# A change to a kernel

A Trainium2 kernel in raw Bass. Each change is traced through the code before it is run; then its result is given, and at the end why.

## The inputs

From the reference program:

~~~python
kernel_name = 'mk_decoder_preln_d1_seqx_r8_4acd30'
~~~

The reference program's inputs, by name, type and shape:

~~~text
x: float32 [32, 56, 256]
ctx_2048: float32 [32, 1500, 256]
mask_BxS2_ik0: int32 [32, 1500]
L0_attn_gamma: float32 [256]
L0_attn_Wq: float32 [256, 2048]
L0_attn_Wkv: float32 [256, 256]
L0_attn_Wo: float32 [2048, 256]
L0_xattn_Wq: float32 [256, 256]
L0_xattn_bq: float32 [256]
L0_xattn_Wk: float32 [256, 256]
L0_xattn_bk: float32 [256]
L0_xattn_Wv: float32 [256, 256]
L0_xattn_bv: float32 [256]
L0_xattn_Wo: float32 [256, 256]
L0_xattn_bo: float32 [256]
L0_xattn_ln_gamma: float32 [256]
L0_xattn_ln_beta: float32 [256]
L0_xattn_residual_scale: float32 []
L0_ffn_gate_w: float32 [1024, 256]
L0_ffn_gate_b: float32 [1024]
L0_ffn_val_w: float32 [1024, 256]
L0_ffn_val_b: float32 [1024]
L0_ffn_out_w: float32 [256, 1024]
L0_ffn_out_b: float32 [256]
~~~

## The kernel

This version passes the check below. Parts that the changes do not touch are left out, as marked.

~~~python
from contextlib import ExitStack
import numpy as np
import concourse.bass as bass
from concourse import mybir
from concourse.alu_op_type import AluOpType as ALU
F32 = mybir.dt.float32
F32R = mybir.dt.float32r
BF16 = mybir.dt.bfloat16
I32 = mybir.dt.int32
ACT = mybir.ActivationFunctionType
X = mybir.AxisListType.X
P = 128
BATCH, S, D = 32, 56, 256
T_CTX = 1500
DC = D // P
ROWS = 2 * S
PAIRS = BATCH // 2
AH, DH = 16, 128
XH, HD = 16, 16
HG, HJ = 4, 4
# ... lines 21 to 30 stand in the diff
BC = T_CTX // CHUNK
BT = T_CTX // TILE
PC = 2 * BC
PT = 2 * BT
QW = DC * HE * S
NT = PT // 2
BN = BT // 2
GATES = (7, 8)
SWAP = [HD + n % HD for n in range(2 * HD)]
VW = 2 * HD
ROUND = 12582912.0
LIMIT_LO, LIMIT_HI = float(np.exp(-50.0)), float(np.exp(50.0))
def wait_apart(eng, sem, value, open_sem):
    if not isinstance(value, int):
        value = eng.to_reg(value)
    eng.wait_ge(open_sem, 1)
    eng.wait_ge(sem, value)
class Chain:
    def __init__(self, eng, sem, base=0):
        self.eng, self.sem, self.base, self.n = eng, sem, base, 0
    def inc(self, ins):
        self.n += 1
        ins.then_inc(self.sem, 1)
    def value(self):
        return self.base + self.n
    def wait(self):
        self.eng.wait_ge(self.sem, self.value())
    def __call__(self, ins):
        self.inc(ins)
        self.wait()
def block_a(nc, dram, keep):
    rows, queries, gate_q, val_q, out_q, w_scale = keep
    ctx = ExitStack()
    with ctx:
        def sb(name, shape, dt=F32):
            return ctx.enter_context(nc.sbuf_tensor(name, shape, dt))
        def sem(name):
            return ctx.enter_context(nc.semaphore(name))
        w_q = sb("w_q", [P, DC, AH * DH])
        w_kv = sb("w_kv", [P, DC, 2 * DH])
        w_o = sb("w_o", [P, AH, D])
        w_xq = sb("w_xq", [P, DC, D])
        b_xq = sb("b_xq", [P, DC])
# ... lines 74 to 129 stand in the diff
        masked_ready = sem("masked_ready")
        exp_ready = sem("exp_ready")
        probs_ready_a = sem("probs_ready_a")
        probs_turned = sem("probs_turned")
# ... lines 134 to 159 stand in the diff
                c = src.shape[0] // P
                sp.dma_start(w_raw[:, :].rearrange("p (c n) -> p c n", c=c), src.rearrange(how, p=P))\
                  .then_inc(raw_in[n], 16)
# ... lines 163 to 387 stand in the diff
    with ctx:
        def sb(name, shape, dt=F32):
            return ctx.enter_context(nc.sbuf_tensor(name, shape, dt))
        def sem(name):
            return ctx.enter_context(nc.semaphore(name))
        raw = [sb(f"raw{n}", [P, DC, CHUNK]) for n in range(3)]
        high = [sb(f"high{n}", [P, DC, CHUNK], F32R) for n in range(2)]
        low = [sb(f"low{n}", [P, DC, CHUNK], F32R) for n in range(2)]
        w_f = sb("w_f", [P, 2, DC, D])
# ... lines 397 to 405 left out
        exps = [sb(f"exps{n}", [TILE, 2, HR, QW]) for n in range(2)]
        sums = sb("sums_b", [P, 2, HG, S])
# ... lines 408 to 418 left out
        stats = sb("stats_b", [ROWS, 6])
        moments = sb("moments_b", [ROWS, 2])
        var_eps = sb("var_eps_b", [ROWS, 1])
        rstd = sb("rstd_b", [ROWS, 1])
        minus_half = sb("minus_half_b", [ROWS, 1])
# ... lines 424 to 426 left out
        xq = sb("xq", [ROWS, D], BF16)
# ... lines 428 to 438 left out
        score_ps = ctx.enter_context(nc.psum_tensor("score_ps", [P, HR, 512], F32))
        proj_ps = [ctx.enter_context(nc.psum_tensor(f"proj_ps{n}", [P, 512], F32)) for n in range(2)]
# ... lines 441 to 465 left out
        var_ready = sem("var_ready_b")
        rstd_ready = sem("rstd_ready_b")
        xq_ready = sem("xq_ready_b")
# ... lines 469 to 495 left out
        def _(sp):
# ... lines 497 to 499 left out
            sp.dma_start(w_f[:, 0, :, :], SMALL_B[0][1]).then_inc(small_b, 16)
            sp.dma_start(w_f[:, 1, :, :], SMALL_B[1][1]).then_inc(small_b, 16)
            sp.dma_start(mask_i[:, :, :], dram["mask"]).then_inc(mask_in, 16)
            for c in range(3):
                load(c, 0, c)
            for to, of in SMALL_B[2:]:
                sp.dma_start(to, of).then_inc(small_b, 16)
            sp.wait_ge(setup_p, 3)
            for to, of in HEADS_B:
                sp.dma_start(to, of).then_inc(small_b, 16)
            def store(p):
                sp.wait_ge(out_ready, p + 1)
                sp.dma_start(out[p * ROWS:(p + 1) * ROWS, :], y_out[:, :]).then_inc(out_stored, 16)
            def body(i, first, last):
                for c in range(PC):
                    if last and c >= 3:
                        break
                    sp.wait_ge(low_ready, DC * (PC * i + c + 1))
# ... lines 518 to 525 left out
            sp.wait_ge(out_stored, 16 * PAIRS)
        @block.gpsimd
        def _(pool):
            nc.gpsimd.memset(minus_half[:, :], -0.5).then_inc(setup_p, 1)
# ... lines 530 to 535 left out
            def split_low(x, ring, load_n, r):
                for k in range(DC):
                    pool.wait_ge(high_ready, DC * x + k + 1)
                    pool.wait_ge(ctx_in[ring], 16 * load_n)
                    nc.gpsimd.tensor_tensor(low[r][:, k, :], raw[ring][:, k, :], high[r][:, k, :].bitcast(F32),
                                            ALU.subtract).then_inc(low_ready, 1)
            def spread_queries(n, r):
                for k in range(DC):
                    nc.gpsimd.tensor_tensor(
                        spread[r][:, k, :, :],
                        queries[:, k, n * S:(n + 1) * S].unsqueeze(1).to_broadcast([P, HE, S]),
                        head_of[:, :].unsqueeze(2).to_broadcast([P, HE, S]), ALU.mult).then_inc(spread_ready, 1)
# ... lines 548 to 683 left out
                def quantise(k, src, dst):
                    chain(nc.vector.tensor_reduce(amax[:, k:k + 1], src, X, ALU.max, apply_absolute_value=True))
                    chain(nc.vector.tensor_scalar(amax[:, k:k + 1], amax[:, k:k + 1], 1e-5, None, ALU.max))
                    chain(nc.vector.reciprocal(quant[:, k:k + 1], amax[:, k:k + 1]))
                    chain(nc.vector.tensor_scalar(quant[:, k:k + 1], quant[:, k:k + 1], 127.0, None, ALU.mult))
                    chain(nc.vector.tensor_scalar(src, src, quant[:, k:k + 1], ROUND, ALU.mult, ALU.add))
                    for n in ((0, 1) if k == 0 else (2,)):
                        chain.inc(nc.vector.tensor_scalar(dequant[:, n:n + 1], amax[:, k:k + 1], 1.0 / 127.0,
                                                          w_scale[0:ROWS, n:n + 1], ALU.mult, ALU.mult))
                    nc.vector.tensor_scalar(dst, src, -ROUND, None, ALU.add).then_inc(xq_ready if k == 0 else hq_ready, 1)
# ... lines 694 to 773 left out
        def _(pe):
# ... lines 775 to 834 left out
            def side(p, n, ready, value):
                if n:
                    pe.wait_ge(side_read, SIDES * p + n)
                pe.wait_ge(ready, value)
# ... lines 839 to 845 left out
                def turn_rows():
                    side(p, 1, xq_ready, p + 1)
                    for c in range(DC):
                        ins = nc.tensor.transpose(side_ps[:, c * ROWS // 2:(c + 1) * ROWS // 2].bitcast(BF16),
                                                  xq[:, c * P:(c + 1) * P], ident_h[0:ROWS, 0:ROWS])
                    ins.then_inc(side_ready, 1)
# ... lines 852 to 899 left out
def build(nc, dram, out):
    ctx = ExitStack()
    with ctx:
        def sb(name, shape, dt=F32):
            return ctx.enter_context(nc.sbuf_tensor(name, shape, dt))
        keep = (sb("rows", [ROWS, PAIRS, D]), sb("queries", [P, DC, BATCH * S]), sb("gate_q", [P, DC, HID], BF16),
                sb("val_q", [P, DC, HID], BF16), sb("out_q", [P, HID // P, D], BF16), sb("w_scale", [P, 3]))
        block_a(nc, dram, keep)
        block_b(nc, dram, out, keep)
def constants():
    inv_freq = (1.0 / np.float32(10000.0) ** (np.arange(0, DH, 2, dtype=np.float32) / np.float32(DH))).astype(np.float32)
# ... lines 911 to 917 stand in the diff
        "c_cos": np.concatenate([cos, cos], 0),
        "c_sin": np.concatenate([-sin, sin], 0),
        "c_causal": np.where(np.arange(S)[None, :] > pos[:, None], np.float32(-3e38), np.float32(0)).astype(np.float32),
        "c_head_of": (row[:, None] // HD % HE == np.arange(HE)[None, :]).astype(np.float32),
    }
def kernel(x, ctx_2048, mask_BxS2_ik0, L0_attn_gamma, L0_attn_Wq, L0_attn_Wkv, L0_attn_Wo, L0_xattn_Wq, L0_xattn_bq,
           L0_xattn_Wk, L0_xattn_bk, L0_xattn_Wv, L0_xattn_bv, L0_xattn_Wo, L0_xattn_bo, L0_xattn_ln_gamma,
           L0_xattn_ln_beta, L0_xattn_residual_scale, L0_ffn_gate_w, L0_ffn_gate_b, L0_ffn_val_w, L0_ffn_val_b,
           L0_ffn_out_w, L0_ffn_out_b):
# ... lines 927 to 945 left out
    dram = {name: nc.dram_tensor(f"in_{name}", v.shape, mybir.dt.from_np(v.dtype), kind="ExternalInput").ap()
# ... lines 947 to 951 left out
~~~

## The check

Each version is built for the chip and then run in the instruction-level simulator with its race detector on. The run must end, and the outputs must be finite and agree with the reference within bounds. A version can fail by a data race, a semaphore race, a deadlock, NaN or inf, wrong values, a read of memory that it has not written, or a refusal by the build. The simulator fills memory that was never written with NaN and refuses most reads of bytes that still belong to an earlier tile.

## Change 1, to the kernel above

~~~diff
--- before.py
+++ after.py
@@ -21,10 +21,14 @@
 HR, HE = 4, 2
 HID = 4 * D
 EPS = 1e-5
-GROUP = 8
+GROUP = 4
 GROUPS = BATCH // GROUP
 GP = GROUP // 2
 GR = GROUP * S
+AU = AH // 2
+SP = 64
+RING = 3
+TOTALS = (3, 7, 11)
 TILE = 125
 CHUNK = 500
 CT = CHUNK // TILE
@@ -74,56 +78,65 @@
         gamma = sb("gamma", [P, DC])
         cos = sb("cos", [P, S])
         sin = sb("sin", [P, S])
-        causal = sb("causal", [ROWS, S])
+        causal = sb("causal", [P, S])
         ident = sb("ident_a", [P, P])
         ones = sb("ones_a", [P, P])
         w_raw = sb("w_raw", [P, DC * HID])
         w_sum = sb("w_sum", [P, 3])
         w_inv = sb("w_inv", [P, 3])
-        stats = sb("stats", [ROWS, GP, 6])
-        moments = sb("moments", [ROWS, GP, 2])
-        var_eps = sb("var_eps", [ROWS, GP])
-        rstd = sb("rstd", [ROWS, GP])
-        minus_half = sb("minus_half", [ROWS, GP])
+        stats = sb("stats", [ROWS, PAIRS, 6])
+        moments = sb("moments", [ROWS, PAIRS, 2])
+        var_eps = sb("var_eps", [ROWS, PAIRS])
+        rstd = sb("rstd", [ROWS, PAIRS])
+        stats2 = sb("stats2", [ROWS, PAIRS, 6])
+        moments2 = sb("moments2", [ROWS, PAIRS, 2])
+        var_eps2 = sb("var_eps2", [ROWS, PAIRS])
+        rstd2 = sb("rstd2", [ROWS, PAIRS])
+        minus_half = sb("minus_half", [ROWS, PAIRS])
         normed = [sb(f"normed{n}", [ROWS, GP, D]) for n in range(2)]
-        xnT = sb("xnT", [P, DC, GR])
-        swapped = sb("swapped", [P, 2, GR])
-        by_cos = sb("by_cos", [P, 2, GR])
-        by_sin = sb("by_sin", [P, 2, GR])
-        keyT = sb("keyT", [P, GR])
-        qT = sb("qT", [P, AH // 2, GROUP, 2, S])
-        values = sb("values", [S, GROUP, DH])
-        masked = sb("masked", [ROWS, 2, AH // 2, S])
-        maxima = sb("maxima", [ROWS, 2, AH // 2])
-        probs = sb("probs", [ROWS, 2, AH // 2, S])
-        sums = sb("sums", [ROWS, 2, AH // 2])
-        probsT = sb("probsT", [S, AH // 2 * ROWS])
-        outT = sb("outT", [P, AH, GR])
-        banks = [ctx.enter_context(nc.psum_tensor(f"a_bank{i}", [P, 512], F32)) for i in range(8)]
-        proj_ps = banks[0:2]
-        score_ps = banks[2:4]
-        turn_ps = banks[4:6]
-        out_ps = banks[6:8]
-        x_in = sem("x_in")
+        normed2 = sb("normed2", [ROWS, D])
+        xnT = [sb(f"xnT{n}", [P, DC, GROUP, SP]) for n in range(2)]
+        xn2T = sb("xn2T", [P, DC, ROWS])
+        swapped = [sb(f"swapped{n}", [P, 2 * GR]) for n in range(4)]
+        by_cos = [sb(f"by_cos{n}", [P, 2 * GR]) for n in range(2)]
+        by_sin = [sb(f"by_sin{n}", [P, 2 * GR]) for n in range(2)]
+        keyT = [sb(f"keyT{n}", [P, GROUP, S]) for n in range(2)]
+        values = [sb(f"values{n}", [P, GP, DH]) for n in range(2)]
+        qT = [sb(f"qT{n}", [P, AU, GROUP, 2, SP]) for n in range(2)]
+        masked = sb("masked", [P, AU, 2, S])
+        maxima = sb("maxima", [P, AU, 2])
+        probs = sb("probs", [P, AU, 2, SP])
+        sums = sb("sums", [P, AU, 2])
+        probsT = [sb(f"probsT{n}", [P, AU // 2, 2, S]) for n in range(2)]
+        outT = [sb(f"outT{n}", [P, AH, ROWS]) for n in range(2)]
+        unit_ps = [ctx.enter_context(nc.psum_tensor(f"unit_ps{n}", [P, 512], F32)) for n in range(RING)]
+        score_ps = ctx.enter_context(nc.psum_tensor("a_score_ps", [P, 2, 512], F32))
+        turn_ps = ctx.enter_context(nc.psum_tensor("turn_ps", [P, AU // 2, P], F32))
+        out_ps = ctx.enter_context(nc.psum_tensor("out_ps", [P, 2, 512], F32))
+        x_in = [sem(f"x_in{n}") for n in range(2)]
         small_in = sem("small_in")
         small2_in = sem("small2_in")
-        wq_in = sem("wq_in")
+        wkv_in = sem("wkv_in")
+        wq_in = [sem(f"wq_in{n}") for n in range(4)]
         wo_in = sem("wo_in")
         raw_in = [sem(f"raw_in{n}") for n in range(3)]
+        pads_set = sem("pads_set")
+        ones_set = sem("ones_set")
+        step_a = sem("step_a")
+        w_sums = sem("w_sums")
         raw_used = sem("raw_used")
-        ones_set = sem("ones_set")
-        w_sums = sem("w_sums")
-        w_total = sem("w_total")
-        step_a = sem("step_a")
         var_ready = sem("var_ready")
         rstd_ready = sem("rstd_ready")
         normed_ready = sem("normed_ready")
-        turned = sem("turned")
+        var2_ready = sem("var2_ready")
+        rstd2_ready = sem("rstd2_ready")
+        normed2_ready = sem("normed2_ready")
+        unit_filled = sem("unit_filled")
+        unit_free = [sem(f"unit_free{n}") for n in range(RING)]
         xnT_ready = sem("xnT_ready")
-        proj_ready = sem("proj_ready")
+        xn2T_ready = sem("xn2T_ready")
         swap_ready = sem("swap_ready")
         rot_ready = sem("rot_ready")
-        v_ps_ready = sem("v_ps_ready")
         v_ready = sem("v_ready")
         scores_done = sem("scores_done")
         scores_read = sem("scores_read")
@@ -134,26 +147,53 @@
         probsT_ready = sem("probsT_ready")
         pv_done = sem("pv_done")
         outT_ready = sem("outT_ready")
-        y_done = sem("y_done")
-        y_read = sem("y_read")
-        xq_done = sem("xq_done")
         xq_ready = sem("xq_ready")
         SMALL = 5
         SMALL2 = 2
         W = [(dram["ffn_gate_wT"], "(c p) n -> p c n", gate_q), (dram["ffn_val_wT"], "(c p) n -> p c n", val_q),
              (dram["ffn_out_wT"], "(c p) n -> p c n", out_q)]
+        units = [("norm", 0), ("kv", 0)] + [("q", 0, u) for u in range(AU)] + [("norm", 1), ("kv", 1)]
+        for p in range(PAIRS):
+            g, j = divmod(p, GP)
+            more = [("q", g + 1, AU // 2 * j + k) for k in range(AU // 2)] if g + 1 < GROUPS else []
+            units += more[0:1]
+            if p >= 2:
+                units += [("xq", p - 2)]
+            if j and g + 2 < GROUPS:
+                units += [("norm", g + 2)]
+            units += more[1:2]
+            if p in TOTALS:
+                units += [("total", TOTALS.index(p))]
+            if p:
+                units += [("y", p - 1)]
+            units += more[2:4]
+            if p:
+                units += [("norm2", p - 1)]
+            if j and g + 2 < GROUPS:
+                units += [("kv", g + 2)]
+        units += [("xq", PAIRS - 2), ("y", PAIRS - 1), ("norm2", PAIRS - 1), ("xq", PAIRS - 1)]
+        UNIT = {name: n for n, name in enumerate(units)}
+        ROT = {name: n for n, name in enumerate([name for name in units if name[0] in ("kv", "q")])}
+        def bank(name):
+            return unit_ps[UNIT[name] % RING]
+        def free(name):
+            return unit_free[UNIT[name] % RING]
         block = ctx.enter_context(nc.Block())
         @block.sync
         def _(sp):
-            sp.dma_start(rows[:, :, :], dram["x"].rearrange("(n r) d -> r n d", r=ROWS)).then_inc(x_in, 16)
-            for to, of in ((ident, dram["c_ident"]), (cos, dram["c_cos"]), (sin, dram["c_sin"]),
-                           (causal, dram["c_causal"]), (gamma, dram["attn_gamma"])):
+            x = dram["x"].rearrange("(n r) d -> r n d", r=ROWS)
+            w = dram["attn_Wq"].rearrange("(c p) n -> p c n", p=P)
+            sp.dma_start(rows[:, 0:GP, :], x[:, 0:GP, :]).then_inc(x_in[0], 16)
+            for to, of in ((ident, dram["c_ident"]), (gamma, dram["attn_gamma"]), (cos, dram["c_cos"]), (sin, dram["c_sin"]),
+                           (causal, dram["c_causal"])):
                 sp.dma_start(to[:, :], of).then_inc(small_in, 16)
-            sp.dma_start(w_kv[:, :, :], dram["attn_Wkv"].rearrange("(c p) n -> p c n", p=P)).then_inc(wq_in, 16)
-            sp.dma_start(w_q[:, :, :], dram["attn_Wq"].rearrange("(c p) n -> p c n", p=P)).then_inc(wq_in, 16)
+            sp.dma_start(w_kv[:, :, :], dram["attn_Wkv"].rearrange("(c p) n -> p c n", p=P)).then_inc(wkv_in, 16)
+            for n in range(4):
+                sp.dma_start(w_q[:, :, 512 * n:512 * n + 512], w[:, :, 512 * n:512 * n + 512]).then_inc(wq_in[n], 16)
+            sp.dma_start(rows[:, GP:PAIRS, :], x[:, GP:PAIRS, :]).then_inc(x_in[1], 16)
+            sp.dma_start(w_o[:, :, :], dram["attn_Wo"].rearrange("(h p) n -> p h n", p=P)).then_inc(wo_in, 16)
             sp.dma_start(w_xq[:, :, :], dram["xattn_WqT"].rearrange("(c p) n -> p c n", p=P)).then_inc(small2_in, 16)
             sp.dma_start(b_xq[:, :], dram["xattn_bq"]).then_inc(small2_in, 16)
-            sp.dma_start(w_o[:, :, :], dram["attn_Wo"].rearrange("(h p) n -> p h n", p=P)).then_inc(wo_in, 16)
             for n, (src, how, _) in enumerate(W):
                 if n:
                     sp.wait_ge(raw_used, n)
@@ -163,225 +203,382 @@
         @block.gpsimd
         def _(pool):
             nc.gpsimd.memset(minus_half[:, :], -0.5).then_inc(ones_set, 1)
+            for n in range(2):
+                nc.gpsimd.memset(xnT[n][:, :, :, S:SP], 0.0).then_inc(pads_set, 1)
+            for n in range(2):
+                nc.gpsimd.memset(qT[n][:, :, :, :, S:SP], 0.0).then_inc(pads_set, 1)
+            nc.gpsimd.memset(probs[:, :, :, S:SP], 0.0).then_inc(pads_set, 1)
             nc.gpsimd.memset(ones[:, :], 1.0).then_inc(ones_set, 1)
             pool.wait_ge(ones_set, 2)
-            for n in range(2 * GROUPS):
+            for n, at in enumerate((slice(0, GP), slice(GP, PAIRS))):
                 pool.wait_ge(var_ready, n + 1)
-                nc.gpsimd.tensor_tensor(rstd[:, :], var_eps[:, :], minus_half[:, :], ALU.pow).then_inc(rstd_ready, 1)
+                nc.gpsimd.tensor_tensor(rstd[:, at], var_eps[:, at], minus_half[:, at], ALU.pow).then_inc(rstd_ready, 1)
+            for p in range(PAIRS):
+                pool.wait_ge(var2_ready, p + 1)
+                nc.gpsimd.tensor_tensor(rstd2[:, p:p + 1], var_eps2[:, p:p + 1], minus_half[:, p:p + 1], ALU.pow)\
+                  .then_inc(rstd2_ready, 1)
         @block.vector
         def _(dve):
             chain = Chain(dve, step_a)
-            for n, (src, _, dst) in enumerate(W):
-                dve.wait_ge(raw_in[n], 16)
-                nc.vector.tensor_reduce(w_sum[:, n:n + 1], w_raw[:, :], X, ALU.add, apply_absolute_value=True)\
-                  .then_inc(w_sums, 1)
-                dve.wait_ge(w_total, n + 1)
-                chain(nc.vector.tensor_scalar(w_scale[:, n:n + 1], turn_ps[0][:, n:n + 1], 1.0 / (D * HID), 1e-5,
-                                              ALU.mult, ALU.max))
-                chain(nc.vector.reciprocal(w_inv[:, n:n + 1], w_scale[:, n:n + 1]))
-                chain(nc.vector.tensor_scalar(w_raw[:, :], w_raw[:, :], w_inv[:, n:n + 1], ROUND, ALU.mult, ALU.add))
-                chain(nc.vector.tensor_scalar(w_raw[:, :], w_raw[:, :], -ROUND, -1.0, ALU.add, ALU.max))
-                nc.vector.tensor_scalar(dst[:, :, :].rearrange("p c n -> p (c n)"), w_raw[:, :], 1.0, None, ALU.min)\
-                  .then_inc(raw_used, 1)
-            dve.wait_ge(raw_used, 3)
-            base = chain.n
-            dve.wait_ge(x_in, 16)
-            dve.wait_ge(small_in, 16 * SMALL)
-            def norm(chain, g, extra, shift, which):
-                for p in range(GP):
-                    chain.inc(nc.vector.bn_stats(stats[:, p, :], rows[:, GP * g + p, :]))
-                wait_apart(dve, step_a, chain.value(), x_in)
-                for p in range(GP):
+            def norm_stats(first, last):
+                for p in range(first, last):
+                    chain.inc(nc.vector.bn_stats(stats[:, p, :], rows[:, p, :]))
+                chain.wait()
+                for p in range(first, last):
                     chain.inc(nc.vector.bn_aggr(moments[:, p, :], stats[:, p, :]))
                 chain.wait()
-                nc.vector.tensor_scalar(var_eps[:, :], moments[:, :, 1], extra, shift, ALU.mult, ALU.add)\
-                  .then_inc(var_ready, 1)
-                dve.wait_ge(rstd_ready, 2 * g + which + 1)
-                for p in range(GP):
-                    nc.vector.tensor_scalar(normed[which][:, p, :], rows[:, GP * g + p, :], moments[:, p, 0:1],
-                                            rstd[:, p:p + 1], ALU.subtract, ALU.mult).then_inc(normed_ready, 1)
-            cos8 = cos[:, :].unsqueeze(1).to_broadcast([P, GROUP, S])
-            sin8 = sin[:, :].unsqueeze(1).to_broadcast([P, GROUP, S])
-            def rotary(chain, g, r, dst):
-                dve.wait_ge(swap_ready, (AH + 1) * g + r + 1)
+                nc.vector.tensor_scalar(var_eps[:, first:last], moments[:, first:last, 1], 1.0 + EPS, EPS * EPS,
+                                        ALU.mult, ALU.add).then_inc(var_ready, 1)
+            def norm_rows(g):
+                dve.wait_ge(rstd_ready, 2 if g else 1)
+                for k in range(GP):
+                    p = GP * g + k
+                    nc.vector.tensor_scalar(normed[g % 2][:, k, :], rows[:, p, :], moments[:, p, 0:1], rstd[:, p:p + 1],
+                                            ALU.subtract, ALU.mult).then_inc(normed_ready, 1)
+            def rotary(name):
+                r, g = ROT[name], name[1]
+                w = GR if name[0] == "kv" else 2 * GR
+                n = w // S
+                def by_row(t):
+                    return t.rearrange("p (n s) -> p n s", s=S)
+                dve.wait_ge(unit_filled, UNIT[name] + 1)
+                chain.inc(nc.vector.tensor_tensor(by_row(by_cos[r % 2][:, 0:w]), by_row(bank(name)[:, 0:w]),
+                                                  cos[:, :].unsqueeze(1).to_broadcast([P, n, S]), ALU.mult))
+                dve.wait_ge(swap_ready, r + 1)
+                chain.inc(nc.vector.tensor_tensor(by_row(by_sin[r % 2][:, 0:w]), by_row(swapped[r % 4][:, 0:w]),
+                                                  sin[:, :].unsqueeze(1).to_broadcast([P, n, S]), ALU.mult))
+                chain.wait()
+                nc.vector.sem_inc(free(name), 1)
+                if name[0] == "kv":
+                    dst = keyT[g % 2][:, :, :].rearrange("p b s -> p (b s)")
+                    nc.vector.tensor_tensor(dst, by_cos[r % 2][:, 0:w], by_sin[r % 2][:, 0:w], ALU.add).then_inc(rot_ready, 1)
+                else:
+                    dst = qT[g % 2][:, name[2], :, :, 0:S].rearrange("p b h s -> p h b s")
+                    nc.vector.tensor_tensor(dst, by_cos[r % 2][:, :].rearrange("p (h b s) -> p h b s", h=2, s=S),
+                                            by_sin[r % 2][:, :].rearrange("p (h b s) -> p h b s", h=2, s=S),
+                                            ALU.add).then_inc(rot_ready, 1)
+            def less_max(p):
+                dve.wait_ge(scores_done, p + 1)
                 chain.inc(nc.vector.tensor_tensor(
-                    by_cos[:, r % 2, :].rearrange("p (b s) -> p b s", b=GROUP),
-                    proj_ps[r % 2][:, 0:GR].rearrange("p (b s) -> p b s", b=GROUP), cos8, ALU.mult))
-                chain.inc(nc.vector.tensor_tensor(
-                    by_sin[:, r % 2, :].rearrange("p (b s) -> p b s", b=GROUP),
-                    swapped[:, r % 2, :].rearrange("p (b s) -> p b s", b=GROUP), sin8, ALU.mult))
+                    masked[:, :, :, :].rearrange("p u b s -> p b u s"),
+                    score_ps[:, :, 0:AU * S].rearrange("p b (u s) -> p b u s", s=S),
+                    causal[:, :].unsqueeze(1).unsqueeze(1).to_broadcast([P, 2, AU, S]), ALU.add))
                 chain.wait()
-                nc.vector.tensor_tensor(dst, by_cos[:, r % 2, :].rearrange("p (b s) -> p b s", b=GROUP),
-                                        by_sin[:, r % 2, :].rearrange("p (b s) -> p b s", b=GROUP), ALU.add).then_inc(rot_ready, 1)
-            def less_max(chain, g, b):
-                dve.wait_ge(scores_done, GROUP * g + b + 1)
-                chain.inc(nc.vector.tensor_tensor(
-                    masked[:, b % 2, :, :], score_ps[b % 2][0:ROWS, 0:GR].rearrange("p (u s) -> p u s", s=S),
-                    causal[:, :].unsqueeze(1).to_broadcast([ROWS, AH // 2, S]), ALU.add))
-                chain.wait()
-                chain(nc.vector.tensor_reduce(maxima[:, b % 2, :], masked[:, b % 2, :, :], X, ALU.max))
-                nc.vector.tensor_tensor(masked[:, b % 2, :, :], masked[:, b % 2, :, :],
-                                        maxima[:, b % 2, :].unsqueeze(2).to_broadcast([ROWS, AH // 2, S]),
+                nc.vector.sem_inc(scores_read, 1)
+                chain(nc.vector.tensor_reduce(maxima[:, :, :], masked[:, :, :, :], X, ALU.max))
+                nc.vector.tensor_tensor(masked[:, :, :, :], masked[:, :, :, :],
+                                        maxima[:, :, :].unsqueeze(3).to_broadcast([P, AU, 2, S]),
                                         ALU.subtract).then_inc(masked_ready, 1)
-            def normalise(chain, g, b):
-                dve.wait_ge(exp_ready, GROUP * g + b + 1)
-                chain(nc.vector.tensor_reduce(sums[:, b % 2, :], probs[:, b % 2, :, :], X, ALU.add))
-                chain(nc.vector.reciprocal(sums[:, b % 2, :], sums[:, b % 2, :]))
-                nc.vector.tensor_tensor(probs[:, b % 2, :, :], probs[:, b % 2, :, :],
-                                        sums[:, b % 2, :].unsqueeze(2).to_broadcast([ROWS, AH // 2, S]),
+            def normalise(p):
+                dve.wait_ge(exp_ready, p + 1)
+                chain(nc.vector.tensor_reduce(sums[:, :, :], probs[:, :, :, 0:S], X, ALU.add))
+                chain(nc.vector.reciprocal(sums[:, :, :], sums[:, :, :]))
+                nc.vector.tensor_tensor(probs[:, :, :, 0:S], probs[:, :, :, 0:S],
+                                        sums[:, :, :].unsqueeze(3).to_broadcast([P, AU, 2, S]),
                                         ALU.mult).then_inc(probs_ready_a, 1)
-            def residual(chain, g, p):
-                dve.wait_ge(y_done, GP * g + p + 1)
-                nc.vector.tensor_tensor(rows[:, GP * g + p, :], proj_ps[p % 2][0:ROWS, 0:D],
-                                        rows[:, GP * g + p, :], ALU.add).then_inc(y_read, 1)
-            STEPS = 2 * 2 * GP + 2 * (AH + 1) + 4 * GROUP
-            for g in range(GROUPS):
-                chain = Chain(dve, step_a, g * STEPS + base)
-                norm(chain, g, 1.0 + EPS, EPS * EPS, 0)
-                rotary(chain, g, 0, keyT[:, :].rearrange("p (b s) -> p b s", b=GROUP))
-                for h in range(AH):
-                    rotary(chain, g, h + 1, qT[:, h // 2, :, h % 2, :])
-                less_max(chain, g, 0)
-                for b in range(GROUP):
-                    if b + 1 < GROUP:
-                        less_max(chain, g, b + 1)
-                    normalise(chain, g, b)
-                    if b % 2 == 0 and b >= 4:
-                        residual(chain, g, b // 2 - 2)
-                residual(chain, g, GP - 2)
-                residual(chain, g, GP - 1)
-                wait_apart(dve, y_read, GP * g + GP, x_in)
-                norm(chain, g, 1.0, EPS, 1)
-                assert chain.n == STEPS
+            def residual(p):
+                dve.wait_ge(unit_filled, UNIT[("y", p)] + 1)
+                chain(nc.vector.tensor_tensor(rows[:, p, :], bank(("y", p))[0:ROWS, 0:D], rows[:, p, :], ALU.add))
+                nc.vector.sem_inc(free(("y", p)), 2)
+                chain(nc.vector.bn_stats(stats2[:, p, :], rows[:, p, :]))
+                chain(nc.vector.bn_aggr(moments2[:, p, :], stats2[:, p, :]))
+                nc.vector.tensor_scalar(var_eps2[:, p:p + 1], moments2[:, p, 1:2], EPS, None, ALU.add).then_inc(var2_ready, 1)
+            def norm2_rows(p):
+                dve.wait_ge(rstd2_ready, p + 1)
+                nc.vector.tensor_scalar(normed2[:, :], rows[:, p, :], moments2[:, p, 0:1], rstd2[:, p:p + 1],
+                                        ALU.subtract, ALU.mult).then_inc(normed2_ready, 1)
+            def quantise(n, part):
+                if part == 0:
+                    dve.wait_ge(raw_in[n], 16)
+                    nc.vector.tensor_reduce(w_sum[:, n:n + 1], w_raw[:, :], X, ALU.add, apply_absolute_value=True)\
+                      .then_inc(w_sums, 1)
+                elif part == 1:
+                    name = ("total", n)
+                    dve.wait_ge(unit_filled, UNIT[name] + 1)
+                    chain(nc.vector.tensor_scalar(w_scale[:, n:n + 1], bank(name)[:, 0:1], 1.0 / (D * HID), 1e-5,
+                                                  ALU.mult, ALU.max))
+                    nc.vector.sem_inc(free(name), 2)
+                    chain(nc.vector.reciprocal(w_inv[:, n:n + 1], w_scale[:, n:n + 1]))
+                    chain.inc(nc.vector.tensor_scalar(w_raw[:, :], w_raw[:, :], w_inv[:, n:n + 1], ROUND, ALU.mult, ALU.add))
+                elif part == 2:
+                    chain.wait()
+                    chain(nc.vector.tensor_scalar(w_raw[:, :], w_raw[:, :], -ROUND, -1.0, ALU.add, ALU.max))
+                    nc.vector.tensor_scalar(W[n][2][:, :, :].rearrange("p c n -> p (c n)"), w_raw[:, :], 1.0, None, ALU.min)\
+                      .then_inc(raw_used, 1)
+            dve.wait_ge(x_in[0], 16)
+            norm_stats(0, GP)
+            norm_rows(0)
+            dve.wait_ge(small_in, 16 * SMALL)
+            dve.wait_ge(pads_set, 5)
+            rotary(("kv", 0))
+            dve.wait_ge(x_in[1], 16)
+            norm_stats(GP, PAIRS)
+            norm_rows(1)
+            for u in range(AU):
+                rotary(("q", 0, u))
+            rotary(("kv", 1))
+            for p in range(PAIRS):
+                g, j = divmod(p, GP)
+                more = [("q", g + 1, AU // 2 * j + k) for k in range(AU // 2)] if g + 1 < GROUPS else []
+                less_max(p)
+                for name in more[0:1]:
+                    rotary(name)
+                normalise(p)
+                for name in more[1:2]:
+                    rotary(name)
+                if j == 0 and g + 2 < GROUPS:
+                    norm_rows(g + 2)
+                for n in range(3):
+                    if p - TOTALS[n] in (-1, 1, 2):
+                        quantise(n, {-1: 0, 1: 1, 2: 2}[p - TOTALS[n]])
+                if p:
+                    residual(p - 1)
+                for name in more[2:3]:
+                    rotary(name)
+                if p:
+                    norm2_rows(p - 1)
+                for name in more[3:4]:
+                    rotary(name)
+                if j and g + 2 < GROUPS:
+                    rotary(("kv", g + 2))
+            residual(PAIRS - 1)
+            norm2_rows(PAIRS - 1)
         @block.scalar
         def _(act):
+            def normed_out(g):
+                name = ("norm", g)
+                act.wait_ge(unit_filled, UNIT[name] + 1)
+                for c in range(DC):
+                    nc.scalar.activation(xnT[g % 2][:, c, :, 0:S],
+                                         bank(name)[:, c * GR:(c + 1) * GR].rearrange("p (b s) -> p b s", s=S),
+                                         ACT.Copy, scale=gamma[:, c:c + 1]).then_inc(xnT_ready, 1)
+                act.wait_ge(xnT_ready, DC * (g + 1))
+                nc.scalar.sem_inc(free(name), 2)
+            def swap(name):
+                r = ROT[name]
+                w = GR if name[0] == "kv" else 2 * GR
+                act.wait_ge(unit_filled, UNIT[name] + 1)
+                if r >= 4:
+                    act.wait_ge(rot_ready, r - 3)
+                nc.scalar.copy(swapped[r % 4][0:64, 0:w], bank(name)[64:128, 0:w])
+                ins = nc.scalar.copy(swapped[r % 4][64:128, 0:w], bank(name)[0:64, 0:w])
+                ins.then_inc(swap_ready, 1)
+                if name[0] == "kv":
+                    g = name[1]
+                    nc.scalar.copy(values[g % 2][:, :, :].rearrange("p k n -> p (k n)"), bank(name)[:, D:2 * D])\
+                      .then_inc(v_ready, 1)
+                    act.wait_ge(v_ready, g + 1)
+                else:
+                    act.wait_ge(swap_ready, r + 1)
+                nc.scalar.sem_inc(free(name), 1)
+            def exps(p):
+                act.wait_ge(masked_ready, p + 1)
+                nc.scalar.activation(probs[:, :, :, 0:S], masked[:, :, :, :], ACT.Exp, scale=DH ** -0.5).then_inc(exp_ready, 1)
+            def probs_out(p, k):
+                act.wait_ge(probs_turned, 2 * p + k + 1)
+                nc.scalar.copy(probsT[k][:, :, :, :],
+                               turn_ps[:, :, :].rearrange("p u (h s) -> p u h s", h=2)[:, :, :, 0:S]).then_inc(probsT_ready, 1)
+            def out_half(p, k, b):
+                act.wait_ge(pv_done, 2 * p + k + 1)
+                ins = nc.scalar.copy(outT[p % 2][:, AU * k:AU * (k + 1), b * S:(b + 1) * S],
+                                     out_ps[:, b, 0:AU * S].rearrange("p (h s) -> p h s", s=S))
+                ins.then_inc(outT_ready, 1)
+            def normed2_out(p):
+                name = ("norm2", p)
+                act.wait_ge(unit_filled, UNIT[name] + 1)
+                nc.scalar.copy(xn2T[:, :, :].rearrange("p c s -> p (c s)"), bank(name)[:, 0:DC * ROWS]).then_inc(xn2T_ready, 1)
+                act.wait_ge(xn2T_ready, p + 1)
+                nc.scalar.sem_inc(free(name), 2)
+            def queries_out(p):
+                name = ("xq", p)
+                act.wait_ge(unit_filled, UNIT[name] + 1)
+                for n in range(DC):
+                    nc.scalar.activation(queries[:, n, p * ROWS:(p + 1) * ROWS], bank(name)[:, n * ROWS:(n + 1) * ROWS],
+                                         ACT.Identity, bias=b_xq[:, n:n + 1]).then_inc(xq_ready, 1)
+                act.wait_ge(xq_ready, DC * (p + 1))
+                nc.scalar.sem_inc(free(name), 2)
             act.wait_ge(small_in, 16 * SMALL)
+            act.wait_ge(pads_set, 5)
+            normed_out(0)
+            swap(("kv", 0))
+            for u in range(AU):
+                swap(("q", 0, u))
+            normed_out(1)
+            swap(("kv", 1))
             act.wait_ge(small2_in, 16 * SMALL2)
-            for g in range(GROUPS):
-                for c in range(DC):
-                    act.wait_ge(turned, 2 * DC * g + c + 1)
-                    nc.scalar.activation(xnT[:, c, :], turn_ps[c][:, 0:GR], ACT.Copy, scale=gamma[:, c:c + 1])\
-                      .then_inc(xnT_ready, 1)
-                for r in range(AH + 1):
-                    act.wait_ge(proj_ready, (AH + 1) * g + r + 1)
-                    nc.scalar.copy(swapped[0:64, r % 2, :], proj_ps[r % 2][64:128, 0:GR])
-                    nc.scalar.copy(swapped[64:128, r % 2, :], proj_ps[r % 2][0:64, 0:GR]).then_inc(swap_ready, 1)
-                    if r == 0:
-                        for k in range(2):
-                            act.wait_ge(v_ps_ready, 2 * g + k + 1)
-                            nc.scalar.copy(values[:, 4 * k:4 * k + 4, :].rearrange("p b n -> p (b n)"),
-                                           score_ps[k][0:S, :]).then_inc(v_ready, 1)
-                def exps(b):
-                    act.wait_ge(masked_ready, GROUP * g + b + 1)
-                    if b >= 2:
-                        act.wait_ge(probs_turned, GROUP * g + b - 1)
-                    nc.scalar.activation(probs[:, b % 2, :, :], masked[:, b % 2, :, :], ACT.Exp,
-                                         scale=DH ** -0.5).then_inc(exp_ready, 1)
-                exps(0)
-                for b in range(GROUP):
-                    if b + 1 < GROUP:
-                        exps(b + 1)
-                    act.wait_ge(probs_turned, GROUP * g + b + 1)
-                    for k in range(2):
-                        ins = nc.scalar.copy(probsT[:, k * GR:(k + 1) * GR], turn_ps[k][0:S, 0:GR])
-                    ins.then_inc(probsT_ready, 1)
-                    act.wait_ge(pv_done, GROUP * g + b + 1)
-                    for k in range(2):
-                        ins = nc.scalar.copy(outT[:, 8 * k:8 * k + 8, S * b:S * b + S],
-                                             out_ps[k][:, 0:GR].rearrange("p (h s) -> p h s", s=S))
-                    ins.then_inc(outT_ready, 1)
-                for c in range(DC):
-                    act.wait_ge(turned, 2 * DC * g + DC + c + 1)
-                    nc.scalar.copy(xnT[:, c, :], turn_ps[c][:, 0:GR]).then_inc(xnT_ready, 1)
-                for n in range(DC):
-                    act.wait_ge(xq_done, DC * g + n + 1)
-                    nc.scalar.activation(queries[:, n, g * GR:(g + 1) * GR], out_ps[n % 2][:, 0:GR], ACT.Identity,
-                                         bias=b_xq[:, n:n + 1]).then_inc(xq_ready, 1)
+            for p in range(PAIRS):
+                g, j = divmod(p, GP)
+                more = [("q", g + 1, AU // 2 * j + k) for k in range(AU // 2)] if g + 1 < GROUPS else []
+                for name in more[0:1]:
+                    swap(name)
+                if p >= 2:
+                    queries_out(p - 2)
+                exps(p)
+                if j and g + 2 < GROUPS:
+                    normed_out(g + 2)
+                for name in more[1:2]:
+                    swap(name)
+                probs_out(p, 0)
+                for name in more[2:3]:
+                    swap(name)
+                out_half(p, 0, 0)
+                probs_out(p, 1)
+                out_half(p, 0, 1)
+                for name in more[3:4]:
+                    swap(name)
+                out_half(p, 1, 0)
+                out_half(p, 1, 1)
+                if p:
+                    normed2_out(p - 1)
+                if j and g + 2 < GROUPS:
+                    swap(("kv", g + 2))
+            queries_out(PAIRS - 2)
+            normed2_out(PAIRS - 1)
+            queries_out(PAIRS - 1)
         @block.tensor
         def _(pe):
-            pe.wait_ge(ones_set, 2)
-            for n in range(3):
-                pe.wait_ge(w_sums, n + 1)
-                nc.tensor.matmul(turn_ps[0][:, n:n + 1], ones[:, :], w_sum[:, n:n + 1], start=True, stop=True)\
-                  .then_inc(w_total, 1)
-            pe.wait_ge(small_in, 16 * SMALL)
-            pe.wait_ge(wq_in, 32)
-            pe.wait_ge(wo_in, 16)
-            pe.wait_ge(small2_in, 16 * SMALL2)
-            for g in range(GROUPS):
-                def turn_rows(which):
+            def begin(name):
+                n = UNIT[name]
+                if n >= RING:
+                    pe.wait_ge(unit_free[n % RING], 2 * (n // RING))
+                return unit_ps[n % RING]
+            def norm_turn(g):
+                to = begin(("norm", g))
+                pe.wait_ge(normed_ready, GP * (g + 1))
+                for c in range(DC):
+                    for k in range(GP):
+                        at = c * GR + k * ROWS
+                        ins = nc.tensor.transpose(to[:, at:at + ROWS], normed[g % 2][:, k, c * P:(c + 1) * P],
+                                                  ident[0:ROWS, 0:ROWS])
+                ins.then_inc(unit_filled, 1)
+            def keys_values(g):
+                to = begin(("kv", g))
+                pe.wait_ge(xnT_ready, DC * (g + 1))
+                for c in range(DC):
+                    nc.tensor.matmul(to[:, 0:GR].rearrange("p (b s) -> p b s", s=S), w_kv[:, c, 0:DH],
+                                     xnT[g % 2][:, c, :, 0:S], start=(c == 0), stop=(c == DC - 1))
+                for k in range(GP):
                     for c in range(DC):
-                        for p in range(GP):
-                            if c == 0:
-                                pe.wait_ge(normed_ready, GP * (2 * g + which) + p + 1)
-                            ins = nc.tensor.transpose(turn_ps[c][:, p * ROWS:(p + 1) * ROWS],
-                                                      normed[which][:, p, c * P:(c + 1) * P], ident[0:ROWS, 0:ROWS])
-                        ins.then_inc(turned, 1)
-                turn_rows(0)
-                pe.wait_ge(xnT_ready, 2 * DC * g + DC)
-                for r in range(AH + 1):
-                    if r >= 2:
-                        pe.wait_ge(rot_ready, (AH + 1) * g + r - 1)
-                    w = w_kv[:, :, 0:DH] if r == 0 else w_q[:, :, (r - 1) * DH:r * DH]
+                        for b in range(2):
+                            ins = nc.tensor.matmul(to[SP * b:SP * b + SP, D + k * DH:D + (k + 1) * DH],
+                                                   xnT[g % 2][:, c, 2 * k + b, :], w_kv[:, c, DH:2 * DH],
+                                                   start=(c == 0), stop=(c == DC - 1), skip_group_check=True)
+                ins.then_inc(unit_filled, 1)
+            def heads_q(g, u):
+                to = begin(("q", g, u))
+                pe.wait_ge(xnT_ready, DC * (g + 1))
+                for h in range(2):
                     for c in range(DC):
-                        ins = nc.tensor.matmul(proj_ps[r % 2][:, 0:GR], w[:, c, :], xnT[:, c, :],
+                        at = (2 * u + h) * DH
+                        ins = nc.tensor.matmul(to[:, h * GR:(h + 1) * GR].rearrange("p (b s) -> p b s", s=S),
+                                               w_q[:, c, at:at + DH], xnT[g % 2][:, c, :, 0:S],
                                                start=(c == 0), stop=(c == DC - 1))
-                    ins.then_inc(proj_ready, 1)
-                    if r == 0:
-                        for b in range(GROUP):
-                            for c in range(DC):
-                                ins = nc.tensor.matmul(score_ps[b // 4][0:S, (b % 4) * DH:(b % 4 + 1) * DH],
-                                                       xnT[:, c, b * S:(b + 1) * S], w_kv[:, c, DH:2 * DH],
-                                                       start=(c == 0), stop=(c == DC - 1))
-                            if b % 4 == 3:
-                                ins.then_inc(v_ps_ready, 1)
-                pe.wait_ge(rot_ready, (AH + 1) * (g + 1))
-                pe.wait_ge(v_ready, 2 * g + 2)
-                def scores(b):
-                    if b >= 2:
-                        pe.wait_ge(masked_ready, GROUP * g + b - 1)
-                    for u in range(AH // 2):
-                        ins = nc.tensor.matmul(score_ps[b % 2][0:ROWS, u * S:(u + 1) * S],
-                                               qT[:, u, b, :, :].rearrange("p h s -> p (h s)"),
-                                               keyT[:, b * S:(b + 1) * S], start=True, stop=True)
-                    ins.then_inc(scores_done, 1)
-                def out_rows(p):
-                    pe.wait_ge(outT_ready, GROUP * g + 2 * p + 2)
-                    if p >= 2:
-                        pe.wait_ge(y_read, GP * g + p - 1)
-                    for h in range(AH):
-                        ins = nc.tensor.matmul(proj_ps[p % 2][0:ROWS, 0:D], outT[:, h, p * ROWS:(p + 1) * ROWS],
-                                               w_o[:, h, :], start=(h == 0), stop=(h == AH - 1))
-                    ins.then_inc(y_done, 1)
-                scores(0)
-                scores(1)
-                for b in range(GROUP):
-                    if b:
-                        pe.wait_ge(probsT_ready, GROUP * g + b)
-                    wait_apart(pe, probs_ready_a, GROUP * g + b + 1, wo_in)
-                    for u in range(AH // 2):
-                        ins = nc.tensor.transpose(turn_ps[u // 4][0:S, (u % 4) * ROWS:(u % 4 + 1) * ROWS],
-                                                  probs[:, b % 2, u, :], ident[0:ROWS, 0:ROWS])
-                    ins.then_inc(probs_turned, 1)
-                    if b + 2 < GROUP:
-                        scores(b + 2)
-                    if b >= 2 and b % 2 == 0:
-                        out_rows(b // 2 - 1)
-                    pe.wait_ge(probsT_ready, GROUP * g + b + 1)
-                    if b:
-                        pe.wait_ge(outT_ready, GROUP * g + b)
-                    for k in range(2):
-                        ins = nc.tensor.matmul(out_ps[k][:, 0:GR], values[:, b, :], probsT[:, k * GR:(k + 1) * GR],
-                                               start=True, stop=True)
-                    ins.then_inc(pv_done, 1)
-                out_rows(GP - 1)
-                turn_rows(1)
-                pe.wait_ge(xnT_ready, 2 * DC * (g + 1))
+                ins.then_inc(unit_filled, 1)
+            def scores(p):
+                g, j = divmod(p, GP)
+                pe.wait_ge(rot_ready, ROT[("kv", g)] + 1)
+                if p:
+                    pe.wait_ge(scores_read, p)
+                for u in range(AU):
+                    pe.wait_ge(rot_ready, ROT[("q", g, u)] + 1)
+                    for b in range(2):
+                        for h in range(2):
+                            ins = nc.tensor.matmul(score_ps[SP * h:SP * h + SP, b, u * S:(u + 1) * S],
+                                                   qT[g % 2][:, u, 2 * j + b, h, :], keyT[g % 2][:, 2 * j + b, :],
+                                                   start=True, stop=True, skip_group_check=True)
+                ins.then_inc(scores_done, 1)
+            def turn(p, k):
+                if k == 0:
+                    pe.wait_ge(probs_ready_a, p + 1)
+                if 2 * p + k:
+                    pe.wait_ge(probsT_ready, 2 * p + k)
+                for u in range(AU // 2):
+                    ins = nc.tensor.transpose(turn_ps[:, u, :],
+                                              probs[:, AU // 2 * k + u, :, :].rearrange("p b s -> p (b s)"), ident[:, :])
+                ins.then_inc(probs_turned, 1)
+            def out_heads(p, k):
+                g, j = divmod(p, GP)
+                pe.wait_ge(probsT_ready, 2 * p + k + 1)
+                pe.wait_ge(v_ready, g + 1)
+                if 2 * p + k:
+                    pe.wait_ge(outT_ready, 2 * (2 * p + k))
+                for b in range(2):
+                    ins = nc.tensor.matmul(out_ps[:, b, 0:AU * S], values[g % 2][SP * b:SP * b + SP, j, :],
+                                           probsT[k][SP * b:SP * b + SP, :, :, :].rearrange("p u h s -> p (u h s)"),
+                                           start=True, stop=True)
+                ins.then_inc(pv_done, 1)
+            def out_rows(p):
+                to = begin(("y", p))
+                pe.wait_ge(wo_in, 16)
+                pe.wait_ge(outT_ready, 4 * (p + 1))
+                for h in range(AH):
+                    ins = nc.tensor.matmul(to[0:ROWS, 0:D], outT[p % 2][:, h, :], w_o[:, h, :], start=(h == 0),
+                                           stop=(h == AH - 1))
+                ins.then_inc(unit_filled, 1)
+            def norm2_turn(p):
+                to = begin(("norm2", p))
+                pe.wait_ge(normed2_ready, p + 1)
+                for c in range(DC):
+                    ins = nc.tensor.transpose(to[:, c * ROWS:(c + 1) * ROWS], normed2[:, c * P:(c + 1) * P],
+                                              ident[0:ROWS, 0:ROWS])
+                ins.then_inc(unit_filled, 1)
+            def cross_q(p):
+                to = begin(("xq", p))
+                pe.wait_ge(small2_in, 16 * SMALL2)
+                pe.wait_ge(xn2T_ready, p + 1)
                 for n in range(DC):
                     for c in range(DC):
-                        ins = nc.tensor.matmul(out_ps[n % 2][:, 0:GR], w_xq[:, c, n * P:(n + 1) * P], xnT[:, c, :],
+                        ins = nc.tensor.matmul(to[:, n * ROWS:(n + 1) * ROWS], w_xq[:, c, n * P:(n + 1) * P], xn2T[:, c, :],
                                                start=(c == 0), stop=(c == DC - 1))
-                    ins.then_inc(xq_done, 1)
+                ins.then_inc(unit_filled, 1)
+            def total(n):
+                to = begin(("total", n))
+                pe.wait_ge(ones_set, 2)
+                pe.wait_ge(w_sums, n + 1)
+                nc.tensor.matmul(to[:, 0:1], ones[:, :], w_sum[:, n:n + 1], start=True, stop=True).then_inc(unit_filled, 1)
+            pe.wait_ge(small_in, 16 * SMALL)
+            norm_turn(0)
+            pe.wait_ge(wkv_in, 16)
+            pe.wait_ge(pads_set, 5)
+            keys_values(0)
+            for u in range(AU):
+                if u % 2 == 0:
+                    pe.wait_ge(wq_in[u // 2], 16)
+                heads_q(0, u)
+            norm_turn(1)
+            keys_values(1)
+            for p in range(PAIRS):
+                g, j = divmod(p, GP)
+                more = [AU // 2 * j + k for k in range(AU // 2)] if g + 1 < GROUPS else []
+                scores(p)
+                for u in more[0:1]:
+                    heads_q(g + 1, u)
+                if p >= 2:
+                    cross_q(p - 2)
+                if j and g + 2 < GROUPS:
+                    norm_turn(g + 2)
+                for u in more[1:2]:
+                    heads_q(g + 1, u)
+                if p in TOTALS:
+                    total(TOTALS.index(p))
+                if p:
+                    out_rows(p - 1)
+                turn(p, 0)
+                for u in more[2:3]:
+                    heads_q(g + 1, u)
+                out_heads(p, 0)
+                turn(p, 1)
+                for u in more[3:4]:
+                    heads_q(g + 1, u)
+                out_heads(p, 1)
+                if p:
+                    norm2_turn(p - 1)
+                if j and g + 2 < GROUPS:
+                    keys_values(g + 2)
+            cross_q(PAIRS - 2)
+            out_rows(PAIRS - 1)
+            norm2_turn(PAIRS - 1)
+            cross_q(PAIRS - 1)
 def block_b(nc, dram, out, keep):
     rows, queries, gate_q, val_q, out_q, w_scale = keep
     ctx = ExitStack()
@@ -911,7 +1108,7 @@
     angle = np.arange(S, dtype=np.float32)[:, None] * inv_freq[None, :]
     cos, sin = np.cos(angle).astype(np.float32).T, np.sin(angle).astype(np.float32).T
     row = np.arange(P)
-    pos = np.arange(ROWS) % S
+    pos = np.arange(P) % SP
     return {
         "c_ident": np.eye(P, dtype=np.float32),
         "c_ident_h": np.eye(P, dtype=mybir.dt.np(BF16)),
~~~

### Trace

1. The hunks, in order.
- Constants: `GROUP` goes 8→4, so GROUPS=8, GP=2, GR=224. New: AU=8, SP=64, RING=3, `TOTALS = (3, 7, 11)`.
- Block A buffers: 64-row padded `xnT`, `qT`, `probs`, 128-row `masked`, second norm buffers, double-buffered `keyT`, `values`, `probsT`, `outT`, and four `swapped` buffers.
- PSUM: three `unit_ps` banks, `score_ps` with 2, `turn_ps` [P,4,128] with 1, `out_ps` with 2.
- Semaphores: `unit_filled`, `unit_free[0..2]`, `pads_set`, `var2_ready` and others.
- A `units` list with maps `UNIT` and `ROT`.
- Sync: split loads. Pool: pad memsets and pow ops. Vector, scalar and tensor programs rewritten around units.
- `constants`: `pos = np.arange(P) % SP`.

2. PSUM space: 3+2+1+2 = 8 banks, and each `unit_ps` tile is 512 fp32 = 2 KiB. A kv unit uses columns 0:224 for keys and 256:512 for values. A q unit uses 0:448, `norm` uses 0:448, and scores use 8*56=448 per bank. All fit.

3. Padding. Are rows 56..63 written before they are read? `memset(xnT[n][:, :, :, S:SP], 0.0)`, the `qT` ones and the `probs` one make five increments. PE, DVE and ACT each execute `wait_ge(pads_set, 5)` before the first padded use. With zero queries in the pad rows, scores are 0. The causal rows have `pos` 56..63, so no column is masked there and the sums are nonzero. No NaN arises in the pad rows.

4. Is the unit order the same everywhere? For one p the list gives q, xq(p-2), norm(g+2), q, total, y(p-1), q, q, norm2(p-1), kv(g+2). The PE loop calls `heads_q`, `cross_q`, `norm_turn`, `heads_q`, `total`, `out_rows`, then the later two `heads_q`, `norm2_turn`, `keys_values`. These agree, so `unit_filled` reaches UNIT+1 exactly when that unit is done. DVE rotary order matches `ROT` too: kv0, eight q, kv1, then four q per p, and kv(g+2) when j=1.

5. Buffer reuse at a middle trip, p=2g+1.
- `keyT[g%2]` is rewritten by rotary kv(g+2) after `less_max(p)` waited `scores_done` p+1, so its reader is done.
- `values[g%2]` is rewritten by ACT after `out_half(p, 1, 1)` waited `pv_done` 2p+2.
- `probs` is rewritten by `exps(p)` after `probs_out(p-1, 1)` waited `probs_turned` 2p.
- `masked` is rewritten after `normalise(p-1)` waited `exp_ready` p.
- `swapped[r % 4]` is guarded by `rot_ready` r-3.

6. A bank read by two engines. Rotary reads `bank(name)` for `by_cos` after `unit_filled` only, and the wait on `swap_ready` now comes after that read, where it used to come before. ACT's `swap` reads the same bank after the same `unit_filled`. The Trainium skill's PSUM page says ScalarE-read with VectorE-read on one bank and quadrant collides on the chip. Whether the simulator's detector counts two reads is not printed, since no bytes are written. This stays open as a possible B.

7. Ring credits. `begin` executes `pe.wait_ge(unit_free[n % RING], 2 * (n // RING))`, so every earlier unit in the bank must have given 2. Credits: norm, norm2 and xq get 2 from ACT. kv and q get 1 from DVE plus 1 from ACT. y gets 2 from DVE in `residual`. total gets 2 from DVE in `quantise(n, 1)`. All sums are right. When does each arrive?

8. Unit numbers. The start gives norm0=0, kv0=1, q=2..9, norm1=10, kv1=11. p=0 (g=0, j=0) adds four q: 12..15. p=1 adds q16, norm(2)17, q18, y0=19, q20, q21, norm2(0)=22, kv2=23. p=2 adds q24, xq0=25, q26, y1=27, q28, q29, norm2(1)=30. p=3 (g=1, j=1) adds q(2,4)=31, xq1=32, norm3=33, q(2,5)=34, total0=35, y2=36, q(2,6)=37, q(2,7)=38, norm2(2)=39, kv3=40.

9. First trips. At p=0, q12 waits `unit_free[0]` ≥ 8, meaning units 0,3,6,9 are freed. DVE and ACT free unit 9 in their opening section without needing anything later. At p=1, y0=19 waits for unit 16, freed by ACT's first swap and by DVE's rotary before `normalise(1)`. q20 waits for norm(2)=17, freed in `normed_out`, which ACT reaches after `exps(1)`. norm2(0)=22 waits for y0=19, freed in `residual(0)` before DVE's `norm2_rows(0)`. All advance.

10. p=2: DVE runs `quantise(0, 0)` since 2-3 = -1. It waits `raw_in[0]` ≥ 16, from a DMA with no earlier wait, and increments `w_sums`. PE at p=3 runs `total(0)`, filling unit 35 in bank 35%3=2. Its wait `w_sums` ≥ 1 is met.

11. Who frees unit 35, and when? Only `nc.vector.sem_inc(free(name), 2)` in part 1. That part runs where `{-1: 0, 1: 1, 2: 2}[p - TOTALS[n]]` gives 1, which is p=4, not p=3. The next user of bank 2 is unit 38, `heads_q(2, 7)`, still inside p=3, since only y2 and q(2,6) stand between.

12. PE at unit 38 waits `unit_free[2]` ≥ 2*(38//3) = 24. Bank 2 units before it are 2,5,...,35: twelve units. Eleven freed give 22. PE needs the last 2.

13. Could DVE reach p=4's part 1 without unit 38? At p=3 DVE runs `less_max(3)`, rotary q31, `normalise(3)`, rotary q34, no quantise for n=0 (3-3=0 is not in the tuple), `residual(2)`, rotary q37, `norm2_rows(2)`, then rotary q(2,7). That last waits `unit_filled` ≥ 39. PE cannot fill unit 38, so DVE stops there. Even past it, `less_max(4)` needs `scores(4)`, which PE issues after `heads_q(2, 7)`. ACT does not free total units; it stops in `swap(("q", 2, 7))` at the same `unit_filled` value. The cycle is closed: PE waits for DVE, and DVE waits for PE.

14. Is it schedule dependent? No. The three queues are in program order and the counts are exact, with no spare increments on `unit_free[2]`.

15. Remaining places, briefly. `residual` waits on its chain before freeing y. `xn2T` is rewritten by `normed2_out(p-1)` after `queries_out(p-2)` waited for its reader. `outT[p%2]` is rewritten at p after `normed2_out(p-1)` of trip p-1 (norm2(p-2), later than y(p-2)) was seen filled. No other certain fault appears.

16. Weighing: the deadlock at unit 38 is certain on every schedule. The double read of a unit bank is earlier in time but depends on whether the check counts two reads. The forecast is that the kernel hangs at p=3, with PE waiting for `unit_free[2]` to reach 24 while it holds 22.

Verdict before the run: it deadlocks (chance of passing: 3 in 100).

### Result

The version failed with a data race.

~~~text
PsumBankConflict: PSUM bank conflict (core 0): Activation READ(unit_ps1) and the earlier DVE READ(unit_ps1) both use PSUM bank 1, partitions 64-95, and nothing orders them: the earlier instruction is DVE instruction #8 and engine Activation is only synchronized with DVE instructions through #7.
Prior Instruction I-134 : DVE TensorTensor wait:S[unit_filled]>=2 out=[dt.float32@by_cos0_set:[[448, 128], [1, 224]]] in=[dt.float32@unit_ps1_set:[[512, 128], [1, 224]], dt.float32@cos_set:[[56, 128], [0, 4], [1, 56]]] op=AluOpType.mult  update:S[step_a]++1
Current Instruction I-1123 : ACT TensorCopy wait:S[unit_filled]>=2 out=[dt.float32@swapped0_set:[[448, 64], [1, 224]]] in=[dt.float32@unit_ps1_set+32768:[[512, 64], [1, 224]]] 
~~~

## Trying a fix

Step 6 names the pair: DVE's `by_cos` product (I-134) and ACT's first `swap` copy (I-1123), both on `unit_ps1`, unit kv0. `rotary` must wait first for `swap_ready` and, for kv, `v_ready`, as `values` reads that bank too. Steps 11 to 13 need `total` freed in its own trip.

~~~diff
--- before.py
+++ after.py
@@ -243,7 +243,9 @@
                     return t.rearrange("p (n s) -> p n s", s=S)
                 dve.wait_ge(unit_filled, UNIT[name] + 1)
+                dve.wait_ge(swap_ready, r + 1)
+                if name[0] == "kv":
+                    dve.wait_ge(v_ready, g + 1)
                 chain.inc(nc.vector.tensor_tensor(by_row(by_cos[r % 2][:, 0:w]), by_row(bank(name)[:, 0:w]),
                                                   cos[:, :].unsqueeze(1).to_broadcast([P, n, S]), ALU.mult))
-                dve.wait_ge(swap_ready, r + 1)
                 chain.inc(nc.vector.tensor_tensor(by_row(by_sin[r % 2][:, 0:w]), by_row(swapped[r % 4][:, 0:w]),
                                                   sin[:, :].unsqueeze(1).to_broadcast([P, n, S]), ALU.mult))
@@ -330,6 +332,6 @@
                     norm_rows(g + 2)
                 for n in range(3):
-                    if p - TOTALS[n] in (-1, 1, 2):
-                        quantise(n, {-1: 0, 1: 1, 2: 2}[p - TOTALS[n]])
+                    if p - TOTALS[n] in (-1, 0, 2):
+                        quantise(n, {-1: 0, 0: 1, 2: 2}[p - TOTALS[n]])
                 if p:
                     residual(p - 1)
~~~

ACT finishes every read of a kv or q bank before DVE reads it, and PE still needs both credits. ACT reaches these copies without that rotary, so no cycle is added. At p=3 DVE now frees unit 35 before `residual(2)`; PE fills it after `xq1` is freed, so unit 38 gets its 24. Part 2 still follows two trips later. A further fault in the rewritten block A, hidden by the early stop, is the remaining risk. Chance of passing: 80 in 100.

The patched version passed the check.

The run confirms that the patched version passes; it was not run on a chip. The earlier wait orders the two reads, so the fault is cured rather than quieted. It gives up the overlap of `by_cos` with ACT's copies out of that bank. The move of `quantise` part 1 was not tested alone, so the run does not prove that it was needed; the counts of steps 11 to 13 support it.

## Why change 1 failed

Two reads of one PSUM bank and quadrant by different engines count as a conflict: the message shows it, and the Trainium skill's PSUM page says that a ScalarE read against a VectorE read raises `PSUM_COLLISION` and mostly returns wrong data. Before the change, `rotary` began with its wait on `swap_ready`. The change put that wait below the `by_cos` product, so nothing after `unit_filled` orders that read against ACT's copies from the same bank. On a chip, the two reads running at the same time could raise that error and return wrong data.

The trace in hindsight. Step 6 found the pair, the shared wait and the skill's rule, then left it open because "no bytes are written". That assumed that the checker might follow bytes alone. The check's text names a data race and does not mention banks, but the skill's rule covers reads against reads, and that was reason enough to forecast a failure here.

Step 16 then put the certain deadlock first, although kv0 is unit 1 and the hang comes at unit 38. Nothing orders the bank reads on any schedule, so that fault is met first. Step 16 itself rightly called the double read earlier in time; its forecast that the run hangs at p=3 was wrong.

The deadlock of steps 10 to 14 recounts correctly, but the failing version stopped before reaching it, so no run showed it. The patched version does not have it: part 1 runs at p=3, ahead of the `rotary` for unit 37. Step 15 has a slip in an index: trip p-1 calls `normed2_out(p-2)`, not `normed2_out(p-1)`; its conclusion about `outT` stands.

To carry over. When a wait moves below a read of a PSUM bank, or one fill semaphore releases both ScalarE and VectorE, check that something orders the two engines on that bank and quadrant, even if both only read; then rank faults by the first trip that meets them.
